# A change to a kernel

A Trainium2 kernel in raw Bass for eight cores. Each change is traced through the code before it is run; then its result is given, and at the end why.

## The inputs

From the reference program:

~~~python
kernel_name = 'mk_recurrent_d1_jaxref_4096_94b1a7'
def setup_inputs(seed: int = 0):
    np.random.seed(seed)
    _w = jnp.asarray
    def _L0_attn_setup():
        import jax, jax.numpy as jnp
        import numpy as np
        N_HEADS = 32
        N_KV_HEADS = 16
        N_EMBD = 4096
        HEAD_DIM = N_EMBD // N_HEADS
        GROUPS = N_HEADS // N_KV_HEADS
        KV_DIM = N_KV_HEADS * HEAD_DIM
        SCALE = 1.0 / np.sqrt(np.float32(N_HEADS))
        key = jax.random.key(seed)
        ks = jax.random.split(key, 4)
        B, T, C = (1, 2048, N_EMBD)
        s = 1.0 / np.sqrt(np.float32(C))
        return {'x': jax.random.normal(ks[0], (B, T, C), dtype=jnp.float32), 'Wq': jax.random.normal(ks[1], (C, C), dtype=jnp.float32) * s, 'bq': jnp.zeros((C,), dtype=jnp.float32), 'Wk': jax.random.normal(ks[2], (KV_DIM, C), dtype=jnp.float32) * s, 'bk': jnp.zeros((KV_DIM,), dtype=jnp.float32), 'Wv': jax.random.normal(ks[3], (KV_DIM, C), dtype=jnp.float32) * s, 'bv': jnp.zeros((KV_DIM,), dtype=jnp.float32)}
    _L0_attn_in = _L0_attn_setup()
    def _L0_ffn_setup():
        import jax, jax.numpy as jnp
        import numpy as np
        R = 16
        ALPHA = 32
        SCALING = ALPHA / R
        E = 8
        TOP_K = 2
        key = jax.random.key(seed)
        ks = jax.random.split(key, 5)
        B, S, D = (4, 2048, 4096)
        x = jax.random.normal(ks[0], (B, S, D), dtype=jnp.float32)
        base_W = jax.random.normal(ks[1], (D, D), dtype=jnp.float32) * 0.02
        router_W = jax.random.normal(ks[2], (E, D), dtype=jnp.float32) * 0.02
        lora_A = jax.random.normal(ks[3], (E, D, R), dtype=jnp.float32) * 0.02
        lora_B = jax.random.normal(ks[4], (E, R, D), dtype=jnp.float32) * 0.02
        return {'x': x, 'base_W': base_W, 'router_W': router_W, 'lora_A': lora_A, 'lora_B': lora_B}
    _L0_ffn_in = _L0_ffn_setup()
    _d = {
        "L0_attn_x": _L0_attn_in["x"],
        "L0_attn_Wq": _L0_attn_in["Wq"],
        "L0_attn_bq": _L0_attn_in["bq"],
        "L0_attn_Wk": _L0_attn_in["Wk"],
        "L0_attn_bk": _L0_attn_in["bk"],
        "L0_attn_Wv": _L0_attn_in["Wv"],
        "L0_attn_bv": _L0_attn_in["bv"],
        "L0_ffn_base_W": _L0_ffn_in["base_W"],
        "L0_ffn_router_W": _L0_ffn_in["router_W"],
        "L0_ffn_lora_A": _L0_ffn_in["lora_A"],
        "L0_ffn_lora_B": _L0_ffn_in["lora_B"],
    }
    _x0 = _d["L0_attn_x"]
    _d["L0_attn_x"] = jax.random.normal(jax.random.fold_in(jax.random.key(seed), 1), (4, 2048, 4096), dtype=_x0.dtype)
    del _x0
    return _d
~~~

## The kernel

This version passes the check below. Parts that the changes do not touch are left out, as marked.

~~~python
import numpy as np
import ml_dtypes
import concourse.bass as bass
import concourse.mybir as mybir
from concourse.bass_utils import run_bass_kernel_spmd
from contextlib import ExitStack
F32 = mybir.dt.float32
BF16 = mybir.dt.bfloat16
AF = mybir.ActivationFunctionType
ALU = mybir.AluOpType
AX = mybir.AxisListType
T = 2048
C = 4096
NCH = 32
NH = 8
SCALE = 1.0 / float(np.sqrt(np.float32(32)))
EPS = 1e-5
NEG = -1e30
G = 5
NHALF = NH * 48
NPT = 24
NPTT = 24
NT = 8
LAG = 8.0
LAST_LAG = 4.0
NF = NH * 16
NSTEP = NH * 32
def step_of(s):
    r = s % 32
    pair = r // 4
    return s // 32, pair if r % 2 else 15 - pair, (r // 2) % 2
def halves_of(s):
    i, qb, _ = step_of(s)
    r = s % 32
    first = 48 * i + r + (r + 1) // 2
    nk = 128 * (qb + 1)
    return [(first + h, k, min(nk, k + 1024)) for h, k in enumerate(range(0, nk, 1024))]
def step_of_half(n):
    r = n % 48
    return 32 * (n // 48) + (2 * (r // 3) + (1 if r % 3 == 2 else 0))
def max_no(s):
    return sum(3 if len(halves_of(r)) == 2 else 1 for r in range(s + 1))
def ring_places(blocks):
    place, older, pos, owner = [], [], 0, [None] * blocks
    for n in range(NHALF):
        _, k0, k1 = next(h for h in halves_of(step_of_half(n)) if h[0] == n)
        w = (k1 - k0) // 128
        if pos + w > blocks:
            pos = 0
        place.append(pos)
        older.append(sorted({o for o in owner[pos:pos + w] if o is not None}))
        owner[pos:pos + w] = [n] * w
        pos += w
    return place, older
def base_row(f):
    return f // 16, (15 - f % 16 // 2) if f % 2 == 0 else f % 16 // 2
def base_no(i, m):
    return 16 * i + (2 * (15 - m) if m >= 8 else 2 * m + 1)
def ts_order(i):
    return (0, 1, 2, 3) if i == 0 else (3, 0, 2, 1)
def kvq_no(tile):
    kind, i, ts = tile[0:3]
    at = ts_order(i).index(ts)
    if i == 0:
        return 4 * at + {"K": 0, "V": 1, "Q": 2}[kind] + (tile[3] if kind == "Q" else 0)
    if kind == "Q":
        return 16 * i + 8 + 4 * (at // 2) + 2 * tile[3] + at % 2
    return 16 * i + {"K": at, "V": 4 + at}[kind]
def v_no(i, ts):
    return 4 * i + ts_order(i).index(ts)
def build_order():
    kvq = []
    for p in range(1, NH):
        tiles = [("K", p, ts) for ts in ts_order(p)] + [("V", p, ts) for ts in ts_order(p)]
        tiles += [("Q", p, ts, j) for pair in ((3, 0), (2, 1)) for j in range(2) for ts in pair]
# ... lines 76 to 79 left out
        last = f >= NF - 16
        lead = 1 if last else (3 * p) // 7 + f % 2
        for k in range(2):
            at = max(0, 32 * (f // 16) + 4 * p + 2 * (f % 2) - lead + k * last)
            base_at.setdefault(at, []).append((("F",) + base_row(f), k))
    pt_older, ptt_older = ring_places(NPT)[1], ring_places(NPTT)[1]
    items, soon, late, put = [], [], [], set()
    clock, vector_free, scalar_free, exp_end = 0.0, 0.0, 0.0, {}
    def put_item(it):
        nonlocal clock
        if it[0] == "X" and it[2] == 0 and it[1] >= 4:
            put_needed(("O", it[1] - 4))
        items.append(it)
        put.add(it)
        if it[0] == "O":
            clock = max(clock, exp_end[halves_of(it[1])[-1][0]] + 3.0) + 0.06 * (step_of(it[1])[1] + 1)
        elif it[0] == "S":
            clock = max(clock, exp_end.get(halves_of(it[1])[it[2]][0] - 2, 0.0) + 0.2)
            clock += (halves_of(it[1])[it[2]][2] - halves_of(it[1])[it[2]][1]) / 2400.0
    def put_ready():
        soon.sort()
        while soon and soon[0][0] <= clock:
            put_item(soon.pop(0)[1])
    def put_needed(it):
        soon.sort()
        while it not in put:
            put_item(soon.pop([e[1][0] for e in soon].index(it[0]))[1])
    def put_piece(tile, k):
        nonlocal clock
        put_ready()
        if tile[0] == "F" and k == 0 and base_no(*tile[1:]) >= G:
            f = base_no(*tile[1:]) - G
            put_needed(("O", 32 * (f // 16) + 4 * (f % 16 // 2) + 2 + f % 2))
        put_item(("P", tile, k))
        clock += 1.75
        late[:] = [(c - 1, it) for c, it in late]
        while late and late[0][0] <= 0:
            put_item(late.pop(0)[1])
        if tile[0] == "V" and k == 3:
            late.append((1, ("VT", tile[1], tile[2])))
    def free_for(n):
        steps = [step_of_half(q) for m in (pt_older[n - 2] if n >= 2 else []) for q in ptt_older[m] + [m - NT]]
        for t in range(max(steps + [-1]) + 1):
            put_needed(("O", t))
        if n >= 2:
            t = step_of_half(n - 2)
            put_needed(("X", t, n - 2 - halves_of(t)[0][0]))
# ... lines 127 to 174 left out
    def begin(tile):
        b = last.index(min(last))
        bank[tile], prev[tile] = b, holder[b]
        last[b], holder[b] = 10 ** 6, tile
    def end(tile):
        ends[tile] = pieces - 1
        last[bank[tile]] = ends[tile]
    for ts in range(4):
        for tile in [("K", 0, ts), ("V", 0, ts), ("Q", 0, ts, 0), ("Q", 0, ts, 1)]:
# ... lines 184 to 187 left out
    for it in items:
# ... lines 189 to 195 left out
def build_program():
    nc = bass.Bass("TRN2", target_bir_lowering=False)
    xb = nc.dram_tensor("xb", [4, 128, NCH, 512], F32, kind="ExternalInput")
    wkqv = nc.dram_tensor("wkqv", [33, 128, 4096], F32, kind="ExternalInput")
    wf = nc.dram_tensor("wf", [NH, 128, 8192], F32, kind="ExternalInput")
    lBi = nc.dram_tensor("lBi", [NH, 128, 256], F32, kind="ExternalInput")
    rti = nc.dram_tensor("rti", [128, 256], F32, kind="ExternalInput")
    bqi = nc.dram_tensor("bqi", [128, 16], F32, kind="ExternalInput")
    bki = nc.dram_tensor("bki", [128, 8], F32, kind="ExternalInput")
    bvi = nc.dram_tensor("bvi", [128, 8], F32, kind="ExternalInput")
    idbi = nc.dram_tensor("idbi", [128, 128], BF16, kind="ExternalInput")
    idfi = nc.dram_tensor("idfi", [8, 8], F32, kind="ExternalInput")
    maski = nc.dram_tensor("maski", [128, 128], BF16, kind="ExternalInput")
    xsel = nc.dram_tensor("xsel", [NH, T, 256], F32, kind="ExternalInput")
    out = nc.dram_tensor("out", [NH, T, 256], F32, kind="ExternalOutput")
    ORDER = build_order()
    ENDS, BANK, PREV = count_order(ORDER)
    with ExitStack() as stack:
        en = stack.enter_context
        xn = en(nc.sbuf_tensor("xn", [128, 4, NCH, 512], BF16))
        wr = [en(nc.sbuf_tensor("wr%d" % r, [128, 4096], BF16)) for r in range(2)]
        wfs = en(nc.sbuf_tensor("wfs", [128, 8192], BF16))
        kT = [en(nc.sbuf_tensor("kT%d" % r, [128, T], BF16)) for r in range(2)]
        vt = [en(nc.sbuf_tensor("vt%d" % r, [128, T], BF16)) for r in range(2)]
        qT = [en(nc.sbuf_tensor("qT%d" % j, [128, T], BF16)) for j in range(2)]
        pp = en(nc.sbuf_tensor("pp", [128, 128 * (NPT + NPTT)], BF16))
        midgT = en(nc.sbuf_tensor("midgT", [128, T], BF16))
        gt = en(nc.sbuf_tensor("gt", [128, G * 256], F32))
        vT = en(nc.sbuf_tensor("vT", [128, 512], BF16))
        lB = en(nc.sbuf_tensor("lB", [128, 256], BF16))
        idb = en(nc.sbuf_tensor("idb", [128, 128], BF16))
        ones = en(nc.sbuf_tensor("ones", [128, 32], BF16))
        idf = en(nc.sbuf_tensor("idf", [8, 8], F32))
        maskn = en(nc.sbuf_tensor("maskn", [128, 128], BF16))
        bq = en(nc.sbuf_tensor("bq", [128, 16], F32))
        bk = en(nc.sbuf_tensor("bk", [128, 8], F32))
        bv = en(nc.sbuf_tensor("bv", [128, 8], F32))
        konst = en(nc.sbuf_tensor("konst", [128, 1], F32))
        negm = en(nc.sbuf_tensor("negm", [128, 12], F32))
        rsum = en(nc.sbuf_tensor("rsum", [128, 12], F32))
        rcp = en(nc.sbuf_tensor("rcp", [128, 4], F32))
        PT, PT_OLD = ring_places(NPT)
        PTT, PTT_OLD = ring_places(NPTT)
# ... lines 239 to 252 left out
        S = en(nc.psum_tensor("S", [128, 2048], F32))
        Ob = en(nc.psum_tensor("Ob", [128, 512], F32))
        pj = [en(nc.psum_tensor("pj%d" % b, [128, 512], F32)) for b in range(3)]
        Tb = pj[2]
        Tb16 = Tb.bitcast(BF16)
        sums, sqs = S[:, 1024:1536], S[:, 1536:2048]
        sem = {}
        for n in (["const_in", "cast_in", "konst_set", "sq_done", "sq_used", "p32_v", "p32_s", "mean_mm",
                   "ln_row", "ln_act", "xn_op", "lg_mm", "lg_ev", "gate_v", "gate_s", "mid_mm", "mid_done",
                   "pj_mm", "kvq_free", "s_mm", "masked", "max_done", "exp_done", "t_mm", "t_ev", "o_mm",
                   "sum_done", "rcp_done", "o_ev", "th_done", "g_done", "lb_in", "v_in"] + ["t_in%d" % n for n in range(NT)]
                  + ["xin%d" % n for n in range(16)]
                  + ["wr%d_in%d" % (r, k) for r in range(2) for k in range(4)]
                  + ["wf_in0", "wf_in1", "la_in0", "la_in1"]
                  + ["preset%d" % n for n in range(8)]
                  + ["out_st%d" % n for n in range(G)]):
            sem[n] = en(nc.semaphore(n))
        def ring_no(tile):
            kind, i = tile[0], tile[1]
            if i == 0:
                return {"K": 0, "V": 1}[kind]
            return {"K": 4 * i - 2, "V": 4 * i - 1, "Q": 4 * i + (tile[3] if kind == "Q" else 0)}[kind]
        def ring_chunks(k):
            return [8 * m + 2 * k + c for m in range(4) for c in range(2)]
        def av_ready(n):
            return sem["t_in%d" % (n % NT)], 16 * (n // NT + 1)
        def probs(n, k0, k1):
            return pp[:, 128 * PT[n]:128 * PT[n] + k1 - k0]
        def probs_t(n, k0, k1):
            return pp[:, 128 * (NPT + PTT[n]):128 * (NPT + PTT[n]) + k1 - k0]
        def block(ts):
            return slice(512 * ts, 512 * ts + 512)
        def tensor_program(E):
            def wait_bank(tile):
                old = PREV[tile]
                if old is not None and old[0] == "F":
                    E.wait_ge(sem["g_done"], base_no(old[1], old[2]) + 2)
                elif old is not None:
                    E.wait_ge(sem["kvq_free"], kvq_no(old) + 1)
            def proj_piece(tile, k):
                ts, dst = tile[2], pj[BANK[tile]]
                if tile[0] == "Q" and tile[1] == 0:
                    w, n = wfs[:, 4096 * tile[3]:4096 * (tile[3] + 1)], 0
                    insem = sem["wf_in%d" % tile[3]]
                else:
                    n = ring_no(tile) // 2
                    w, insem = wr[ring_no(tile) % 2], sem["wr%d_in%d" % (ring_no(tile) % 2, k)]
                E.wait_ge(insem, 16 * (n + 1))
                if k == 0:
                    wait_bank(tile)
                chunks = ring_chunks(k) if tile[1] > 0 else range(8 * k, 8 * k + 8)
                for no, ch in enumerate(chunks):
                    if tile == ("K", 0, ts) and ch % 4 == 0:
                        E.wait_ge(sem["xn_op"], 16 * ts + 2 * (ch // 4) + 2)
                    m = nc.tensor.matmul(dst[:, :], w[:, 128 * ch:128 * ch + 128], xn[:, ts, ch, :],
                                         start=(k == 0 and no == 0), stop=(k == 3 and no == 7))
                m.then_inc(sem["pj_mm"], 1)
            def base_piece(tile, k):
                _, i, tb = tile
                dst = pj[BANK[tile]][:, 0:256]
                E.wait_ge(sem["wf_in%d" % k], 16 + 64 * (i + 1))
                if k == 0:
                    wait_bank(tile)
                for ch in range(16 * k, 16 * k + 16):
                    m = nc.tensor.matmul(dst, xn[:, tb // 4, ch, 128 * (tb % 4):128 * (tb % 4) + 128], wfs[:, 256 * ch:256 * ch + 256],
                                     start=(ch == 0), stop=False)
                if k == 1:
                    E.wait_ge(sem["lb_in"], 16 * (i + 1))
                    if i == 0 and tb == 15:
                        E.wait_ge(sem["mid_done"], 4)
                    m = nc.tensor.matmul(dst, midgT[:, 128 * tb:128 * tb + 128], lB[:, :], start=False, stop=True)
                m.then_inc(sem["pj_mm"], 1)
            def statistics(ts, e):
                n = 8 * ts + e
# ... lines 327 to 337 left out
            def means(ts):
                E.wait_ge(sem["p32_v"], ts + 1)
                E.wait_ge(sem["p32_s"], ts + 1)
                nc.tensor.matmul(sums, mean, p32[0], start=True, stop=True)
                nc.tensor.matmul(sqs, mean, p32[1], start=True, stop=True).then_inc(sem["mean_mm"], 1)
            def low_rank(ts):
                if ts == 2:
                    E.wait_ge(sem["ln_row"], 6 * 3 + 3)
                for ch in range(NCH):
                    if ts == 0 and ch % 16 == 0:
                        E.wait_ge(sem["la_in%d" % (ch // 16)], 16)
                    w = lA[ch // 16][:, 128 * (ch % 16):128 * (ch % 16) + 128]
                    m = nc.tensor.matmul(S[:, block(ts)], w, xn[:, ts, ch, :], start=(ch == 0), stop=(ch == NCH - 1))
                m.then_inc(sem["mid_mm"], 1)
            E.wait_ge(sem["konst_set"], 3)
# ... lines 353 to 355 left out
            for ts in range(4):
                for n, tile in enumerate([("K", 0, ts), ("V", 0, ts)]):
# ... lines 358 to 361 left out
                    if tile == ("K", 0, 3):
                        E.wait_ge(sem["cast_in"], 16)
                        for ch in range(NCH):
                            for t4 in range(4):
                                m = nc.tensor.matmul(Ob[32 * t4:32 * t4 + 8, :], rt[:, 8 * ch:8 * ch + 8], xn[:, t4, ch, :],
                                                     start=(ch == 0), stop=(ch == NCH - 1))
                        m.then_inc(sem["lg_mm"], 1)
                if ts == 3:
                    E.wait_ge(sem["lg_ev"], 4)
                    E.wait_ge(sem["const_in"], 16 * 6)
                    for tc in range(16):
                        m = nc.tensor.transpose(Tb[:, 8 * tc:8 * tc + 8], lgT[:, 128 * tc:128 * tc + 128], idf[:, :])
                    m.then_inc(sem["t_mm"], 1)
                for k in range(4):
                    proj_piece(("Q", 0, ts, 0), k)
                    if k == 0 and ts < 3:
# ... lines 378 to 380 left out
                if ts == 3:
                    for r in range(2):
                        E.wait_ge(sem["gate_v"], 10)
                        E.wait_ge(sem["t_ev"], r + 1)
                        for b in range(8):
                            tc = 8 * r + b
                            m = nc.tensor.transpose(Tb16[:, 128 * b:128 * b + 128], wrep[:, 128 * tc:128 * tc + 128], idb[:, :])
                        m.then_inc(sem["t_mm"], 1)
                low_rank(ts)
            E.wait_ge(sem["t_ev"], 3)
            for it in ORDER:
                if it[0] == "P":
# ... lines 393 to 395 left out
                        proj_piece(it[1], it[2])
                elif it[0] == "S":
                    s, h = it[1], it[2]
                    i, qb, j = step_of(s)
                    n, k0, k1 = halves_of(s)[h]
                    if h == 0:
                        E.wait_ge(sem["kvq_free"], max(kvq_no(("K", i, t)) for t in range(qb // 4 + 1)) + 1)
                        E.wait_ge(sem["kvq_free"], kvq_no(("Q", i, qb // 4, j)) + 1)
                    if n < 2:
                        E.wait_ge(sem["mid_done"], 4)
                    else:
                        E.wait_ge(sem["exp_done"], n - 1)
                    slot = S[:, 1024 * (n % 2):1024 * (n % 2) + 1024]
                    for k in range(k0, k1, 512):
                        e = min(k1, k + 512)
                        m = nc.tensor.matmul(slot[:, k - k0:e - k0], qT[j][:, 128 * qb:128 * qb + 128],
                                             kT[i % 2][:, k:e], start=True, stop=True)
                    m.then_inc(sem["s_mm"], 1)
                elif it[0] == "O":
                    s = it[1]
                    i, qb, j = step_of(s)
                    E.wait_ge(sem["v_in"], 16 * max(v_no(i, t) + 1 for t in range(qb // 4 + 1)))
                    if s > 0:
                        E.wait_ge(sem["o_ev"], s)
                    for n, k0, k1 in halves_of(s):
                        E.wait_ge(*av_ready(n))
                        for k in range(k0, k1, 128):
                            m = nc.tensor.matmul(Ob[:, 0:128],
                                                 probs_t(n, k0, k1)[:, k - k0:k - k0 + 128], vt[i % 2][:, k:k + 128],
                                                 start=(k == 0), stop=(k == 128 * qb))
                    m.then_inc(sem["o_mm"], 1)
        def vector_program(E):
            nc.vector.memset(konst[:, :], EPS).then_inc(sem["konst_set"], 1)
            nc.vector.memset(ones[:, :], 1.0).then_inc(sem["konst_set"], 1)
            nc.vector.memset(mean, 1.0 / (32 * C)).then_inc(sem["konst_set"], 1)
            for ts in range(4):
                r0 = 6 * ts
                E.wait_ge(sem["sq_used"], 8 * ts + 8)
                nc.vector.tensor_copy(p32[0], sums).then_inc(sem["p32_v"], 1)
                E.wait_ge(sem["mean_mm"], ts + 1)
                nc.vector.tensor_copy(m32, sums).then_inc(sem["ln_row"], 1)
                E.wait_ge(sem["ln_row"], r0 + 1)
                nc.vector.tensor_mul(v32, m32, m32).then_inc(sem["ln_row"], 1)
                E.wait_ge(sem["ln_row"], r0 + 2)
                nc.vector.tensor_sub(v32, sqs, v32).then_inc(sem["ln_row"], 1)
                E.wait_ge(sem["ln_row"], r0 + 3)
                nc.vector.tensor_scalar(v32, v32, 0.0, None, ALU.max).then_inc(sem["ln_row"], 1)
                E.wait_ge(sem["ln_act"], 2 * ts + 2)
                nc.vector.tensor_copy(rb, r32).then_inc(sem["ln_row"], 1)
                nc.vector.scalar_tensor_tensor(mb, m32, -1.0, r32, ALU.mult, ALU.mult).then_inc(sem["ln_row"], 1)
                E.wait_ge(sem["ln_row"], r0 + 6)
                for q in range(8):
                    xq = xn[:, ts, 4 * q:4 * q + 4, :]
                    n = 16 * ts + 2 * q
                    nc.vector.tensor_mul(xq, xq, rb.unsqueeze(1).to_broadcast([128, 4, 512])).then_inc(sem["xn_op"], 1)
                    E.wait_ge(sem["xn_op"], n + 1)
                    nc.vector.tensor_add(xq, xq, mb.unsqueeze(1).to_broadcast([128, 4, 512])).then_inc(sem["xn_op"], 1)
                    if ts == 0 and q == 0:
                        E.wait_ge(sem["const_in"], 16 * 6)
                        nc.vector.tensor_scalar(bq[:, :], bq[:, :], SCALE, None, ALU.mult).then_inc(sem["konst_set"], 1)
                        nc.vector.tensor_scalar(bv[:, :], bv[:, :], 0.5, None, ALU.mult).then_inc(sem["konst_set"], 1)
            E.wait_ge(sem["lg_mm"], 1)
            for t4 in range(4):
                nc.vector.tensor_copy(lgT[:, block(t4)], Ob[32 * t4:32 * t4 + 8, :]).then_inc(sem["lg_ev"], 1)
            E.wait_ge(sem["t_mm"], 1)
            nc.vector.tensor_copy(lgn, Tb[:, 0:128]).then_inc(sem["t_ev"], 1)
            E.wait_ge(sem["t_ev"], 1)
            e8 = "p (c e) -> p c e"
            lgn3, l03, kp3, ex3 = (a.rearrange(e8, e=8) for a in (lgn, l0, kp, ex))
            nc.vector.tensor_reduce(m1, lgn3, AX.X, ALU.max).then_inc(sem["gate_v"], 1)
            E.wait_ge(sem["gate_v"], 1)
            nc.vector.tensor_sub(l03, lgn3, m1.unsqueeze(2).to_broadcast([128, 16, 8])).then_inc(sem["gate_v"], 1)
            E.wait_ge(sem["gate_v"], 2)
            nc.vector.tensor_scalar(kp, l0, 0.0, None, ALU.is_ge).then_inc(sem["gate_v"], 1)
            E.wait_ge(sem["gate_v"], 3)
            nc.vector.scalar_tensor_tensor(kp, kp, NEG, l0, ALU.mult, ALU.add).then_inc(sem["gate_v"], 1)
            E.wait_ge(sem["gate_v"], 4)
            nc.vector.tensor_reduce(m2, kp3, AX.X, ALU.max).then_inc(sem["gate_v"], 1)
# ... lines 474 to 481 left out
            nc.vector.tensor_mul(kp3, ex3, iv.unsqueeze(2).to_broadcast([128, 16, 8])).then_inc(sem["g_done"], 1)
            E.wait_ge(sem["g_done"], 1)
# ... lines 484 to 486 left out
                E.wait_ge(sem["t_mm"], r + 2)
                nc.vector.tensor_copy(wbig[:, 1024 * r:1024 * r + 1024], Tb16[:, :]).then_inc(sem["t_ev"], 1)
            E.wait_ge(sem["t_ev"], 3)
# ... lines 490 to 492 left out
            for it in ORDER:
                if it[0] == "S":
# ... lines 495 to 498 left out
                    c = 3 * (s % 4)
                    E.wait_ge(sem["s_mm"], n + 1)
                    if s >= 4 and h == 0:
                        E.wait_ge(sem["exp_done"], halves_of(s - 4)[-1][0] + 1)
                    if h == both:
                        diag = S[:, 1024 * (n % 2) + k1 - k0 - 128:1024 * (n % 2) + k1 - k0]
                        nc.vector.tensor_add(diag, diag, maskn[:, :]).then_inc(sem["masked"], 1)
                        E.wait_ge(sem["masked"], s + 1)
                    nc.vector.tensor_reduce(negm[:, c + h:c + h + 1], row, AX.X, ALU.max,
                                            negate=True).then_inc(sem["max_done"], 1)
                    if both and h == 1:
                        E.wait_ge(sem["max_done"], max_no(s) - 1)
                        nc.vector.tensor_tensor(negm[:, c + 2:c + 3], negm[:, c:c + 1], negm[:, c + 1:c + 2],
                                                ALU.min).then_inc(sem["max_done"], 1)
                elif it[0] == "P" and it[1][0] == "F" and it[2] == 1:
                    _, i, m = it[1]
                    f = base_no(i, m)
                    E.wait_ge(sem["th_done"], f + 1)
                    nc.vector.scalar_tensor_tensor(gslot[f % G], gslot[f % G], 1.0, pj[BANK[it[1]]][:, 0:256],
                                                   ALU.add, ALU.mult).then_inc(sem["g_done"], 1)
                elif it[0] == "O":
                    s = it[1]
                    i, qb, j = step_of(s)
                    f = base_no(i, qb)
                    c = 3 * (s % 4)
                    E.wait_ge(sem["exp_done"], halves_of(s)[-1][0] + 1)
                    if len(halves_of(s)) == 2:
                        nc.vector.tensor_add(rsum[:, c + 2:c + 3], rsum[:, c:c + 1],
                                             rsum[:, c + 1:c + 2]).then_inc(sem["sum_done"], 1)
                        E.wait_ge(sem["sum_done"], 16 * i + s % 32 // 2 + 1)
                        c += 2
                    nc.vector.reciprocal(rcp[:, s % 4:s % 4 + 1], rsum[:, c:c + 1]).then_inc(sem["rcp_done"], 1)
                    E.wait_ge(sem["rcp_done"], s + 1)
                    E.wait_ge(sem["o_mm"], s + 1)
                    E.wait_ge(sem["g_done"], f + 2)
                    gj = gslot[f % G][:, 128 * j:128 * j + 128]
                    nc.vector.scalar_tensor_tensor(gj, Ob[:, 0:128], rcp[:, s % 4:s % 4 + 1], gj,
                                                   ALU.mult, ALU.mult).then_inc(sem["o_ev"], 1)
        def scalar_program(E):
            def evict(tile):
                kind, i, ts = tile[0:3]
                src = pj[BANK[tile]]
                E.wait_ge(sem["pj_mm"], ENDS[tile] + 1)
                if kind == "K":
                    if i >= 2:
                        E.wait_ge(sem["s_mm"], 48 * (i - 1))
                    nc.scalar.activation(kT[i % 2][:, block(ts)], src[:, :], AF.Identity,
                                         bias=bk[:, i:i + 1]).then_inc(sem["kvq_free"], 1)
                elif kind == "V":
                    if v_no(i, ts) > 0:
                        E.wait_ge(sem["v_in"], 16 * v_no(i, ts))
                    nc.scalar.activation(vT[:, :], src[:, :], AF.Identity, bias=bv[:, i:i + 1],
                                         scale=0.5).then_inc(sem["kvq_free"], 1)
                else:
                    j = tile[3]
                    if i >= 1:
                        readers = [r for r in range(32 * (i - 1), 32 * i) if step_of(r)[1] // 4 == ts and step_of(r)[2] == j]
                        E.wait_ge(sem["s_mm"], halves_of(readers[-1])[-1][0] + 1)
                    n = 8 * j + i
                    nc.scalar.activation(qT[j][:, block(ts)], src[:, :], AF.Identity, bias=bq[:, n:n + 1],
                                         scale=SCALE).then_inc(sem["kvq_free"], 1)
            nc.scalar.preload_act_table_set("natural_log_exp_and_others")
            def squares(ts, e):
                n = 8 * ts + e
                E.wait_ge(sem["xin%d" % (n // 2)], 16)
                if n >= 2:
                    E.wait_ge(sem["sq_used"], n - 1)
                nc.scalar.activation(sqb[n % 2], xn[:, ts, 4 * e:4 * e + 4, :], AF.Square).then_inc(sem["sq_done"], 1)
            def partials(ts):
                E.wait_ge(sem["sq_used"], 8 * ts + 8)
                nc.scalar.activation(p32[1], sqs, AF.Identity).then_inc(sem["p32_s"], 1)
            def inverse_root(ts):
                E.wait_ge(sem["ln_row"], 6 * ts + 4)
                nc.scalar.activation(v32, v32, AF.Ln, bias=konst[:, 0:1]).then_inc(sem["ln_act"], 1)
                E.wait_ge(sem["ln_act"], 2 * ts + 1)
                nc.scalar.activation(r32, v32, AF.Exp, scale=-0.5).then_inc(sem["ln_act"], 1)
            for e in range(8):
                squares(0, e)
            E.wait_ge(sem["konst_set"], 3)
            partials(0)
            inverse_root(0)
            for ts in range(4):
                if ts < 3:
                    for e in range(5):
                        squares(ts + 1, e)
                else:
                    nc.scalar.preload_act_table_set("exp_and_others")
                if ts == 0:
                    E.wait_ge(sem["konst_set"], 5)
                evict(("K", 0, ts))
                if ts < 3:
                    for e in range(5, 8):
                        squares(ts + 1, e)
                    partials(ts + 1)
                evict(("V", 0, ts))
                if ts < 3:
                    inverse_root(ts + 1)
                else:
                    E.wait_ge(sem["gate_v"], 5)
                    nc.scalar.activation(ex, l0, AF.Exp).then_inc(sem["gate_s"], 1)
                    nc.scalar.activation(te, m2, AF.Exp).then_inc(sem["gate_s"], 1)
                evict(("Q", 0, ts, 0))
                evict(("Q", 0, ts, 1))
            def preset(f):
                i, m = base_row(f)
                rows = slice(128 * m, 128 * m + 128)
                E.dma_start(out[i, rows, :], xsel[i, rows, :]).then_inc(sem["preset%d" % (f % 8)], 16)
            preset(0)
            preset(1)
            for it in ORDER:
                if it[0] == "X":
# ... lines 610 to 612 left out
                    E.wait_ge(sem["max_done"], max_no(s))
# ... lines 614 to 616 left out
                        E.wait_ge(sem["o_ev"], s - 3)
                    top = c + 2 if len(halves_of(s)) == 2 else c
                    nc.scalar.activation(probs(n, k0, k1), S[:, 1024 * (n % 2):1024 * (n % 2) + k1 - k0], AF.Exp,
                                         bias=negm[:, top:top + 1], scale=1.0,
                                         accum_out=rsum[:, c + h:c + h + 1]).then_inc(sem["exp_done"], 1)
                elif it[0] == "P" and it[1][0] == "F":
                    if it[2] == 1:
                        _, i, m = it[1]
                        f = base_no(i, m)
                        E.wait_ge(sem["pj_mm"], ENDS[it[1]] + 1)
                        if f >= G:
                            E.wait_ge(sem["out_st%d" % (f % G)], 16 * (f // G))
                        nc.scalar.activation(gslot[f % G], pj[BANK[it[1]]][:, 0:256], AF.Tanh,
                                             scale=0.5).then_inc(sem["th_done"], 1)
                        if f + 2 < NF:
                            preset(f + 2)
                elif it[0] == "P" and it[2] == 3:
                    evict(it[1])
        def gpsimd_program(E):
            def load_ring(n, group, k):
                pairs = "p (m k c) -> p k m c"
                E.dma_start(wr[n % 2].rearrange(pairs, m=4, k=4)[:, k],
                            wkqv[group].rearrange(pairs, m=4, k=4)[:, k]).then_inc(sem["wr%d_in%d" % (n % 2, k)], 16)
            def load_first(n, group, k):
                E.dma_start(wr[n][:, 1024 * k:1024 * k + 1024],
                            wkqv[group, :, 1024 * k:1024 * k + 1024]).then_inc(sem["wr%d_in%d" % (n, k)], 16)
            def load_base(i, k):
                if k == 0:
                    E.dma_start(lB[:, :], lBi[i, :, :]).then_inc(sem["lb_in"], 16)
                each4 = "p (h m k c) -> p h k m c"
                E.dma_start(wfs.rearrange(each4, h=2, m=4, k=4)[:, k // 4, k % 4],
                            wf[i].rearrange(each4, h=2, m=4, k=4)[:, k // 4, k % 4]).then_inc(sem["wf_in%d" % (k // 4)], 16)
            def load_x(ts):
                for q in range(4):
                    E.dma_start(xn[:, ts, 8 * q:8 * q + 8, :],
                                xb[ts, :, 8 * q:8 * q + 8, :]).then_inc(sem["xin%d" % (4 * ts + q)], 16)
# ... lines 653 to 665 left out
            E.wait_ge(sem["pj_mm"], ENDS[("K", 0, 3)] + 1)
            for k in range(4):
                load_ring(2, 1, k)
            E.wait_ge(sem["pj_mm"], ENDS[("V", 0, 3)] + 1)
            for k in range(4):
                load_ring(3, 9, k)
            E.wait_ge(sem["pj_mm"], ENDS[("Q", 0, 3, 1)] + 1)
# ... lines 673 to 675 left out
            for it in ORDER:
                if it[0] == "P":
# ... lines 678 to 685 left out
                           ("Q", i, 1, 0): (4 * i + 2, i + 1), ("Q", i, 1, 1): (4 * i + 3, 9 + i)}.get(tile)
                    if k == 3 and nxt is not None and nxt[0] <= 4 * (NH - 1) + 1:
                        E.wait_ge(sem["pj_mm"], done)
                        ring_next += [(nxt[0], nxt[1], q) for q in range(4)]
                    if tile[0] == "F" and base_no(i, tile[2]) % 16 == 15 and k == 1 and i < NH - 1:
                        E.wait_ge(sem["pj_mm"], done)
                        base_next += [(i + 1, q) for q in range(8)]
                    if base_next:
                        E.wait_ge(sem["pj_mm"], done)
                        load_base(*base_next.pop(0))
                    if ring_next:
                        E.wait_ge(sem["pj_mm"], done)
                        load_ring(*ring_next.pop(0))
                elif it[0] == "O" and step_of(it[1])[2] == 1:
# ... lines 700 to 702 left out
                    E.wait_ge(sem["preset%d" % (f % 8)], 16 * (f // 8 + 1))
                    E.wait_ge(sem["o_ev"], s + 1)
                    E.dma_start(out[i, 128 * qb:128 * qb + 128, :], gslot[f % G],
                                accum_op=ALU.add).then_inc(sem["out_st%d" % (f % G)], 16)
            for n in range(G):
                E.wait_ge(sem["out_st%d" % n], 16 * len(range(n, NF, G)))
        def sync_program(E):
            for dst, src in [(idb, idbi), (maskn, maski), (idf, idfi), (bq, bqi), (bk, bki), (bv, bvi)]:
                E.dma_start(dst[:, :], src[:, :]).then_inc(sem["const_in"], 16)
            def transpose_v(i, ts):
                E.wait_ge(sem["kvq_free"], kvq_no(("V", i, ts)) + 1)
                if i >= 2:
                    E.wait_ge(sem["o_mm"], 32 * (i - 1))
                E.dma_start_transpose(vt[i % 2][:, block(ts)].rearrange("p (b d) -> p b d", d=128),
                                      vT[:, :]).then_inc(sem["v_in"], 16)
            for ts in range(4):
                transpose_v(0, ts)
            for it in ORDER:
                if it[0] == "VT":
                    transpose_v(it[1], it[2])
                elif it[0] == "X":
                    n, k0, k1 = halves_of(it[1])[it[2]]
                    E.wait_ge(sem["exp_done"], n + 1)
                    gone = [step_of_half(o) for o in PTT_OLD[n] + ([n - NT] if n >= NT else [])]
                    if gone:
                        E.wait_ge(sem["o_mm"], max(gone) + 1)
                    E.dma_start_transpose(probs_t(n, k0, k1).rearrange("p (b q) -> p b q", q=128),
                                          probs(n, k0, k1)).then_inc(av_ready(n)[0], 16)
        with nc.Block() as block_:
            @block_.tensor
            def _(E):
                tensor_program(E)
            @block_.vector
            def _(E):
                vector_program(E)
            @block_.scalar
            def _(E):
                scalar_program(E)
            @block_.gpsimd
            def _(E):
                gpsimd_program(E)
            @block_.sync
            def _(E):
                sync_program(E)
    return nc
def _head_cols(h):
    return [np.concatenate([np.arange(q * 128, (q + 1) * 128) for q in (8 * h + i, 16 + 8 * h + i)])
            for i in range(NH)]
def _group(w):
    n = w.shape[0]
    return w.T.reshape(NCH, 128, n).transpose(1, 0, 2).reshape(128, NCH * n)
def _host_prep(inputs):
# ... lines 755 to 762 left out
    idb = np.eye(128, dtype=ml_dtypes.bfloat16)
    idf = np.eye(8, dtype=np.float32)
# ... lines 765 to 770 left out
    for h in range(2):
        cols = _head_cols(h)
        kv = [np.arange(1024 * h + 128 * i, 1024 * h + 128 * i + 128) for i in range(NH)]
        qr = [c[128 * j:128 * j + 128] for j in range(2) for c in cols]
        groups = [Wk[r] for r in kv] + [Wv[r] for r in kv] + [Wq[r] for r in qr]
        halves.append(dict(
            wkqv=np.stack([_group(g) for g in groups] + [lAg]).astype(np.float32),
            wf=np.stack([_group(bW[c]) for c in cols]).astype(np.float32),
            lBi=np.stack([lBf[:, c] for c in cols]).astype(np.float32),
            bqi=np.ascontiguousarray(np.stack([bq[r] for r in qr], 1)).astype(np.float32),
            bki=np.ascontiguousarray(np.stack([bk[r] for r in kv], 1)).astype(np.float32),
            bvi=np.ascontiguousarray(np.stack([bv[r] for r in kv], 1)).astype(np.float32)))
    in_maps = []
    for c in range(8):
        b, h = c // 2, c % 2
        if h == 0:
            xb = np.ascontiguousarray(
                x[b].reshape(4, 512, NCH, 128).transpose(0, 3, 2, 1)).astype(np.float32)
# ... lines 789 to 792 left out
def kernel(**inputs):
    in_maps = _host_prep(inputs)
    nc = build_program()
    res = run_bass_kernel_spmd(nc, in_maps, core_ids=list(range(8)))
    outp = np.zeros((4, T, C), dtype=np.float32)
    for c in range(8):
        b = c // 2
        o = np.asarray(res.results[c]["out"], dtype=np.float32)
        for i, cols in enumerate(_head_cols(c % 2)):
            outp[b][:, cols] = o[i]
    return outp
~~~

## The check

Each version is built for the chip and then run in the instruction-level simulator with its race detector on. The run must end, and the outputs must be finite and agree with the reference within bounds. A version can fail by a data race, a semaphore race, a deadlock, NaN or inf, wrong values, a read of memory that it has not written, or a refusal by the build. The simulator fills memory that was never written with NaN and refuses most reads of bytes that still belong to an earlier tile.

## Change 1, to the kernel above

~~~diff
--- before.py
+++ after.py
@@ -58,14 +58,14 @@
     return 16 * i + (2 * (15 - m) if m >= 8 else 2 * m + 1)
 def ts_order(i):
     return (0, 1, 2, 3) if i == 0 else (3, 0, 2, 1)
-def kvq_no(tile):
+def kq_no(tile):
     kind, i, ts = tile[0:3]
     at = ts_order(i).index(ts)
     if i == 0:
-        return 4 * at + {"K": 0, "V": 1, "Q": 2}[kind] + (tile[3] if kind == "Q" else 0)
+        return 3 * at + (1 + tile[3] if kind == "Q" else 0)
     if kind == "Q":
-        return 16 * i + 8 + 4 * (at // 2) + 2 * tile[3] + at % 2
-    return 16 * i + {"K": at, "V": 4 + at}[kind]
+        return 12 * i + 4 + 4 * (at // 2) + 2 * tile[3] + at % 2
+    return 12 * i + at
 def v_no(i, ts):
     return 4 * i + ts_order(i).index(ts)
 def build_order():
@@ -83,7 +83,7 @@
             at = max(0, 32 * (f // 16) + 4 * p + 2 * (f % 2) - lead + k * last)
             base_at.setdefault(at, []).append((("F",) + base_row(f), k))
     pt_older, ptt_older = ring_places(NPT)[1], ring_places(NPTT)[1]
-    items, soon, late, put = [], [], [], set()
+    items, soon, put = [], [], set()
     clock, vector_free, scalar_free, exp_end = 0.0, 0.0, 0.0, {}
     def put_item(it):
         nonlocal clock
@@ -112,11 +112,6 @@
             put_needed(("O", 32 * (f // 16) + 4 * (f % 16 // 2) + 2 + f % 2))
         put_item(("P", tile, k))
         clock += 1.75
-        late[:] = [(c - 1, it) for c, it in late]
-        while late and late[0][0] <= 0:
-            put_item(late.pop(0)[1])
-        if tile[0] == "V" and k == 3:
-            late.append((1, ("VT", tile[1], tile[2])))
     def free_for(n):
         steps = [step_of_half(q) for m in (pt_older[n - 2] if n >= 2 else []) for q in ptt_older[m] + [m - NT]]
         for t in range(max(steps + [-1]) + 1):
@@ -202,7 +197,7 @@
     rti = nc.dram_tensor("rti", [128, 256], F32, kind="ExternalInput")
     bqi = nc.dram_tensor("bqi", [128, 16], F32, kind="ExternalInput")
     bki = nc.dram_tensor("bki", [128, 8], F32, kind="ExternalInput")
-    bvi = nc.dram_tensor("bvi", [128, 8], F32, kind="ExternalInput")
+    bvi = nc.dram_tensor("bvi", [NH, 128, 128], F32, kind="ExternalInput")
     idbi = nc.dram_tensor("idbi", [128, 128], BF16, kind="ExternalInput")
     idfi = nc.dram_tensor("idfi", [8, 8], F32, kind="ExternalInput")
     maski = nc.dram_tensor("maski", [128, 128], BF16, kind="ExternalInput")
@@ -221,7 +216,7 @@
         pp = en(nc.sbuf_tensor("pp", [128, 128 * (NPT + NPTT)], BF16))
         midgT = en(nc.sbuf_tensor("midgT", [128, T], BF16))
         gt = en(nc.sbuf_tensor("gt", [128, G * 256], F32))
-        vT = en(nc.sbuf_tensor("vT", [128, 512], BF16))
+        bv = en(nc.sbuf_tensor("bv", [128, 256], F32))
         lB = en(nc.sbuf_tensor("lB", [128, 256], BF16))
         idb = en(nc.sbuf_tensor("idb", [128, 128], BF16))
         ones = en(nc.sbuf_tensor("ones", [128, 32], BF16))
@@ -229,7 +224,6 @@
         maskn = en(nc.sbuf_tensor("maskn", [128, 128], BF16))
         bq = en(nc.sbuf_tensor("bq", [128, 16], F32))
         bk = en(nc.sbuf_tensor("bk", [128, 8], F32))
-        bv = en(nc.sbuf_tensor("bv", [128, 8], F32))
         konst = en(nc.sbuf_tensor("konst", [128, 1], F32))
         negm = en(nc.sbuf_tensor("negm", [128, 12], F32))
         rsum = en(nc.sbuf_tensor("rsum", [128, 12], F32))
@@ -259,8 +253,8 @@
         sem = {}
         for n in (["const_in", "cast_in", "konst_set", "sq_done", "sq_used", "p32_v", "p32_s", "mean_mm",
                    "ln_row", "ln_act", "xn_op", "lg_mm", "lg_ev", "gate_v", "gate_s", "mid_mm", "mid_done",
-                   "pj_mm", "kvq_free", "s_mm", "masked", "max_done", "exp_done", "t_mm", "t_ev", "o_mm",
-                   "sum_done", "rcp_done", "o_ev", "th_done", "g_done", "lb_in", "v_in"] + ["t_in%d" % n for n in range(NT)]
+                   "pj_mm", "kq_free", "v_done", "bv_in", "bv_half", "s_mm", "masked", "max_done", "exp_done", "t_mm", "t_ev", "o_mm",
+                   "sum_done", "rcp_done", "o_ev", "th_done", "g_done", "lb_in"] + ["t_in%d" % n for n in range(NT)]
                   + ["xin%d" % n for n in range(16)]
                   + ["wr%d_in%d" % (r, k) for r in range(2) for k in range(4)]
                   + ["wf_in0", "wf_in1", "la_in0", "la_in1"]
@@ -287,8 +281,10 @@
                 old = PREV[tile]
                 if old is not None and old[0] == "F":
                     E.wait_ge(sem["g_done"], base_no(old[1], old[2]) + 2)
+                elif old is not None and old[0] == "V":
+                    E.wait_ge(sem["v_done"], v_no(old[1], old[2]) + 1)
                 elif old is not None:
-                    E.wait_ge(sem["kvq_free"], kvq_no(old) + 1)
+                    E.wait_ge(sem["kq_free"], kq_no(old) + 1)
             def proj_piece(tile, k):
                 ts, dst = tile[2], pj[BANK[tile]]
                 if tile[0] == "Q" and tile[1] == 0:
@@ -304,8 +300,13 @@
                 for no, ch in enumerate(chunks):
                     if tile == ("K", 0, ts) and ch % 4 == 0:
                         E.wait_ge(sem["xn_op"], 16 * ts + 2 * (ch // 4) + 2)
-                    m = nc.tensor.matmul(dst[:, :], w[:, 128 * ch:128 * ch + 128], xn[:, ts, ch, :],
-                                         start=(k == 0 and no == 0), stop=(k == 3 and no == 7))
+                    if tile[0] == "V":
+                        for t in range(0, 512, 128):
+                            m = nc.tensor.matmul(dst[:, t:t + 128], xn[:, ts, ch, t:t + 128], w[:, 128 * ch:128 * ch + 128],
+                                                 start=(k == 0 and no == 0), stop=(k == 3 and no == 7))
+                    else:
+                        m = nc.tensor.matmul(dst[:, :], w[:, 128 * ch:128 * ch + 128], xn[:, ts, ch, :],
+                                             start=(k == 0 and no == 0), stop=(k == 3 and no == 7))
                 m.then_inc(sem["pj_mm"], 1)
             def base_piece(tile, k):
                 _, i, tb = tile
@@ -368,7 +369,7 @@
                         m.then_inc(sem["lg_mm"], 1)
                 if ts == 3:
                     E.wait_ge(sem["lg_ev"], 4)
-                    E.wait_ge(sem["const_in"], 16 * 6)
+                    E.wait_ge(sem["const_in"], 16 * 5)
                     for tc in range(16):
                         m = nc.tensor.transpose(Tb[:, 8 * tc:8 * tc + 8], lgT[:, 128 * tc:128 * tc + 128], idf[:, :])
                     m.then_inc(sem["t_mm"], 1)
@@ -399,8 +400,8 @@
                     i, qb, j = step_of(s)
                     n, k0, k1 = halves_of(s)[h]
                     if h == 0:
-                        E.wait_ge(sem["kvq_free"], max(kvq_no(("K", i, t)) for t in range(qb // 4 + 1)) + 1)
-                        E.wait_ge(sem["kvq_free"], kvq_no(("Q", i, qb // 4, j)) + 1)
+                        E.wait_ge(sem["kq_free"], max(kq_no(("K", i, t)) for t in range(qb // 4 + 1)) + 1)
+                        E.wait_ge(sem["kq_free"], kq_no(("Q", i, qb // 4, j)) + 1)
                     if n < 2:
                         E.wait_ge(sem["mid_done"], 4)
                     else:
@@ -414,7 +415,7 @@
                 elif it[0] == "O":
                     s = it[1]
                     i, qb, j = step_of(s)
-                    E.wait_ge(sem["v_in"], 16 * max(v_no(i, t) + 1 for t in range(qb // 4 + 1)))
+                    E.wait_ge(sem["v_done"], max(v_no(i, t) + 1 for t in range(qb // 4 + 1)))
                     if s > 0:
                         E.wait_ge(sem["o_ev"], s)
                     for n, k0, k1 in halves_of(s):
@@ -425,11 +426,27 @@
                                                  start=(k == 0), stop=(k == 128 * qb))
                     m.then_inc(sem["o_mm"], 1)
         def vector_program(E):
+            def halve_bias(i):
+                E.wait_ge(sem["bv_in"], 16 * (i + 1))
+                b = bv[:, 128 * (i % 2):128 * (i % 2) + 128]
+                nc.vector.tensor_scalar(b, b, 0.5, None, ALU.mult).then_inc(sem["bv_half"], 1)
+            def evict_v(i, ts):
+                E.wait_ge(sem["pj_mm"], ENDS[("V", i, ts)] + 1)
+                E.wait_ge(sem["bv_half"], i + 1)
+                if i >= 2:
+                    E.wait_ge(sem["o_mm"], 32 * (i - 1))
+                d = "p (t d) -> p t d"
+                b = bv[:, 128 * (i % 2):128 * (i % 2) + 128].unsqueeze(1).to_broadcast([128, 4, 128])
+                nc.vector.scalar_tensor_tensor(vt[i % 2][:, block(ts)].rearrange(d, d=128),
+                                               pj[BANK[("V", i, ts)]].rearrange(d, d=128), 0.5, b,
+                                               ALU.mult, ALU.add).then_inc(sem["v_done"], 1)
             nc.vector.memset(konst[:, :], EPS).then_inc(sem["konst_set"], 1)
             nc.vector.memset(ones[:, :], 1.0).then_inc(sem["konst_set"], 1)
             nc.vector.memset(mean, 1.0 / (32 * C)).then_inc(sem["konst_set"], 1)
             for ts in range(4):
                 r0 = 6 * ts
+                if ts > 0:
+                    evict_v(0, ts - 1)
                 E.wait_ge(sem["sq_used"], 8 * ts + 8)
                 nc.vector.tensor_copy(p32[0], sums).then_inc(sem["p32_v"], 1)
                 E.wait_ge(sem["mean_mm"], ts + 1)
@@ -451,9 +468,11 @@
                     E.wait_ge(sem["xn_op"], n + 1)
                     nc.vector.tensor_add(xq, xq, mb.unsqueeze(1).to_broadcast([128, 4, 512])).then_inc(sem["xn_op"], 1)
                     if ts == 0 and q == 0:
-                        E.wait_ge(sem["const_in"], 16 * 6)
+                        E.wait_ge(sem["const_in"], 16 * 5)
                         nc.vector.tensor_scalar(bq[:, :], bq[:, :], SCALE, None, ALU.mult).then_inc(sem["konst_set"], 1)
-                        nc.vector.tensor_scalar(bv[:, :], bv[:, :], 0.5, None, ALU.mult).then_inc(sem["konst_set"], 1)
+                if ts == 0:
+                    halve_bias(0)
+            evict_v(0, 3)
             E.wait_ge(sem["lg_mm"], 1)
             for t4 in range(4):
                 nc.vector.tensor_copy(lgT[:, block(t4)], Ob[32 * t4:32 * t4 + 8, :]).then_inc(sem["lg_ev"], 1)
@@ -510,6 +529,10 @@
                         E.wait_ge(sem["max_done"], max_no(s) - 1)
                         nc.vector.tensor_tensor(negm[:, c + 2:c + 3], negm[:, c:c + 1], negm[:, c + 1:c + 2],
                                                 ALU.min).then_inc(sem["max_done"], 1)
+                elif it[0] == "P" and it[1][0] == "K" and it[2] == 3 and it[1][2] == ts_order(it[1][1])[3]:
+                    halve_bias(it[1][1])
+                elif it[0] == "P" and it[1][0] == "V" and it[2] == 3:
+                    evict_v(it[1][1], it[1][2])
                 elif it[0] == "P" and it[1][0] == "F" and it[2] == 1:
                     _, i, m = it[1]
                     f = base_no(i, m)
@@ -543,12 +566,7 @@
                     if i >= 2:
                         E.wait_ge(sem["s_mm"], 48 * (i - 1))
                     nc.scalar.activation(kT[i % 2][:, block(ts)], src[:, :], AF.Identity,
-                                         bias=bk[:, i:i + 1]).then_inc(sem["kvq_free"], 1)
-                elif kind == "V":
-                    if v_no(i, ts) > 0:
-                        E.wait_ge(sem["v_in"], 16 * v_no(i, ts))
-                    nc.scalar.activation(vT[:, :], src[:, :], AF.Identity, bias=bv[:, i:i + 1],
-                                         scale=0.5).then_inc(sem["kvq_free"], 1)
+                                         bias=bk[:, i:i + 1]).then_inc(sem["kq_free"], 1)
                 else:
                     j = tile[3]
                     if i >= 1:
@@ -556,7 +574,7 @@
                         E.wait_ge(sem["s_mm"], halves_of(readers[-1])[-1][0] + 1)
                     n = 8 * j + i
                     nc.scalar.activation(qT[j][:, block(ts)], src[:, :], AF.Identity, bias=bq[:, n:n + 1],
-                                         scale=SCALE).then_inc(sem["kvq_free"], 1)
+                                         scale=SCALE).then_inc(sem["kq_free"], 1)
             nc.scalar.preload_act_table_set("natural_log_exp_and_others")
             def squares(ts, e):
                 n = 8 * ts + e
@@ -584,13 +602,12 @@
                 else:
                     nc.scalar.preload_act_table_set("exp_and_others")
                 if ts == 0:
-                    E.wait_ge(sem["konst_set"], 5)
+                    E.wait_ge(sem["konst_set"], 4)
                 evict(("K", 0, ts))
                 if ts < 3:
                     for e in range(5, 8):
                         squares(ts + 1, e)
                     partials(ts + 1)
-                evict(("V", 0, ts))
                 if ts < 3:
                     inverse_root(ts + 1)
                 else:
@@ -630,7 +647,7 @@
                                              scale=0.5).then_inc(sem["th_done"], 1)
                         if f + 2 < NF:
                             preset(f + 2)
-                elif it[0] == "P" and it[2] == 3:
+                elif it[0] == "P" and it[1][0] != "V" and it[2] == 3:
                     evict(it[1])
         def gpsimd_program(E):
             def load_ring(n, group, k):
@@ -707,19 +724,16 @@
             for n in range(G):
                 E.wait_ge(sem["out_st%d" % n], 16 * len(range(n, NF, G)))
         def sync_program(E):
-            for dst, src in [(idb, idbi), (maskn, maski), (idf, idfi), (bq, bqi), (bk, bki), (bv, bvi)]:
+            for dst, src in [(idb, idbi), (maskn, maski), (idf, idfi), (bq, bqi), (bk, bki)]:
                 E.dma_start(dst[:, :], src[:, :]).then_inc(sem["const_in"], 16)
-            def transpose_v(i, ts):
-                E.wait_ge(sem["kvq_free"], kvq_no(("V", i, ts)) + 1)
+            def load_bias(i):
                 if i >= 2:
-                    E.wait_ge(sem["o_mm"], 32 * (i - 1))
-                E.dma_start_transpose(vt[i % 2][:, block(ts)].rearrange("p (b d) -> p b d", d=128),
-                                      vT[:, :]).then_inc(sem["v_in"], 16)
-            for ts in range(4):
-                transpose_v(0, ts)
+                    E.wait_ge(sem["v_done"], 4 * (i - 1))
+                E.dma_start(bv[:, 128 * (i % 2):128 * (i % 2) + 128], bvi[i, :, :]).then_inc(sem["bv_in"], 16)
+            load_bias(0)
             for it in ORDER:
-                if it[0] == "VT":
-                    transpose_v(it[1], it[2])
+                if it[0] == "P" and it[1][0] == "K" and it[2] == 0 and it[1][2] == ts_order(it[1][1])[0]:
+                    load_bias(it[1][1])
                 elif it[0] == "X":
                     n, k0, k1 = halves_of(it[1])[it[2]]
                     E.wait_ge(sem["exp_done"], n + 1)
@@ -779,7 +793,8 @@
             lBi=np.stack([lBf[:, c] for c in cols]).astype(np.float32),
             bqi=np.ascontiguousarray(np.stack([bq[r] for r in qr], 1)).astype(np.float32),
             bki=np.ascontiguousarray(np.stack([bk[r] for r in kv], 1)).astype(np.float32),
-            bvi=np.ascontiguousarray(np.stack([bv[r] for r in kv], 1)).astype(np.float32)))
+            bvi=np.ascontiguousarray(np.broadcast_to(np.stack([bv[r] for r in kv])[:, None, :],
+                                                     (NH, 128, 128))).astype(np.float32)))
     in_maps = []
     for c in range(8):
         b, h = c // 2, c % 2
~~~

### Trace

1. The diff, in order.
 - `kvq_no` becomes `kq_no`, counting K and Q only: 3 per token block for head 0, 12 per later head.
 - `build_order` loses `late` and the `("VT", ...)` items.
 - `bvi` becomes [8,128,128]; SBUF `vT` goes and `bv` becomes [128,256] F32.
 - Semaphores: `kvq_free` and `v_in` go; `kq_free`, `v_done`, `bv_in`, `bv_half` come.
 - `wait_bank` splits V from K/Q.
 - `proj_piece`: V tiles swap operands, with four 128-column matmuls per chunk into one `pj` bank.
 - `const_in` waits drop to 80; S and O waits are renamed.
 - VectorE gains `halve_bias` and `evict_v`; ScalarE loses the V evict; `konst_set` 5 becomes 4.
 - SyncE loses `transpose_v` and gains `load_bias`; the host broadcasts the bias.

2. Does `kq_no` match ScalarE's issue order? For head 0 it evicts K, Q0, Q1 per block, giving 0,1,2, then 3,4,5, and last 9,10,11. For head 1, K takes 12..15. Q order is pairs (3,0), then (2,1), with j outside ts, and 12+4+4*(at//2)+2j+at%2 gives 16,17 for j=0, 18,19 for j=1, then 20..23. Head 7 ends at 95 of 96. The numbers agree.

3. Are the constant counts right? SyncE now issues five constant DMAs, so `const_in` reaches 80, which the printed waits ask for. `konst_set` gets three memsets and the `bq` scale, 4 in all. That closes on the printed lines; lines 353 to 355 of the tensor program are not shown.

4. Is the new V layout the old one? The Trainium skill's TensorE page gives `lhsT.T @ rhs`. With `xn[:, ts, ch, t:t+128]` stationary and the weight chunk moving, the output is [token, d] at columns t..t+127. `vt` wants token within a block on the partition and d along columns, at 512*ts + 128*b. `evict_v` writes 0.5*psum + bias through matching `(t d)` views, and the bias was halved, so 0.5*(V+b) as before. One PSUM tensor input, one SBUF tensor input, and bf16 to SBUF: legal on VectorE.

5. Is `bv` written before it is read, and kept long enough? Head 0: `load_bias(0)` gives `bv_in` 16, `halve_bias(0)` waits 16 and gives `bv_half` 1, and `evict_v(0, ·)` waits 1. Head 2 reuses half 0: `load_bias(2)` waits `v_done` 4, which head 0's four evicts supply after reading. Head 7 waits 24, meaning heads 0 to 5 are done. The waits `bv_in` 16*(i+1) cannot be met by a partial mix, because load i+1 would have to be in flight beside load i. Could it be? `load_bias(1)` has no wait and may overlap `load_bias(0)` on the counter if SyncE runs ahead. SyncE reaches it at the first K item of head 1 in ORDER; any X before that waits `exp_done` 1, which follows the startup. Whether an X precedes lies partly in omitted order lines. The two loads go to different halves, and `halve_bias(0)` waits 16 while both could contribute. This is a possible semaphore race, held open for the last step.

6. Can VectorE's new waits deadlock the startup? `evict_v(0, ts-1)` precedes block ts statistics. V of block ts-1 needs `xn_op` for that block, already issued by VectorE in the previous trip. On TensorE, V(0,ts-1) precedes Q(0,ts-1,0), so it is not behind the low-rank work of its own block. `means(ts)` needs `p32_v` ts+1, which follows this evict; its call site is in omitted lines. If it sits at the printed `if k == 0 and ts < 3:` inside Q, V is already issued. `evict_v(0,3)` precedes `lg_ev`; TensorE issues V(0,3) before waiting on `lg_ev` 4. No cycle in the printed lines.

7. Does the removed DMA block drop an order that `vt` needs? `evict_v` for head 2 waits `o_mm` 32, all of head 0's steps; for head 7, 192. O waits `v_done` up to the needed block, and increments come from the evicts in order. Bank reuse after V waits `v_done` of that tile. The overwrite and the read are both covered. Whether the last O of head i-2 precedes V(i) in ORDER depends on omitted lines.

8. How do the four V matmuls accumulate in one bank? The line is `start=(k == 0 and no == 0)`, with no test on `t`. `dst` is [128,512] F32, 2048 bytes: exactly one bank, and every output covers 128 partitions, so all four quadrants. The Trainium skill's PSUM page states that a `first_mm` matmul clears the written bits of the whole 2 KiB bank on the quadrants it writes, whatever columns it covers, and leaves the data.
 - Chunk 0, t=0: bits cleared, columns 0..127 written, bits set there.
 - t=128: the whole bank's bits cleared again, including 0..127; only 128..255 set.
 - t=256: only 256..383 set.
 - t=384: only 384..511 set.
 
 Chunk 1, t=0, start False: bits of 0..127 are clear, so it overwrites and chunk 0's product is lost. t=128 and t=256 do the same. t=384 finds its bits set and adds. From chunk 2 (a middle trip) to the last chunk, all four ranges add.

9. Does something make chunk 0 harmless or restore it? Chunk 0 is 128 of 4096 channels with normalized activations and random weights, so it carries about 1/32 of V's variance. For head i>0 `ring_chunks(0)` also begins at 0. No later matmul repeats it. The data stays finite. Tokens 0..127, 128..255 and 256..383 of every 512 lose it, for every head and core: about 18% relative error in V there. The other multi-region starts do not excuse it: the router matmuls into `Ob` use four different quadrants, and the transposes do not accumulate.

10. Is it visible in the output? Row 0 attends only to itself, so its attention result is V itself, gated by a base product of order one; an error of order 0.1 per element reaches `out`. Later rows average many tokens, so the error shrinks beside the residual `xsel`. The bounds' exact size is not printed, yet early rows shift far beyond bf16 rounding.

11. Weighing. The lost first chunk in step 8 occurs on every schedule and in every V tile. The `bv_in` overlap of step 5 depends on SyncE's lead and omitted order lines, so it ranks below. No space growth: 1024 bytes of `vT` and 32 of old `bv` go, 1024 come. The run should end with finite outputs that disagree with the reference because three quarters of V's rows lack their first 128 channels.

Verdict before the run: it gives wrong values (chance of passing: 5 in 100).

### Result

The version failed with a semaphore race.

~~~text
SemaphoreRace: DVE (I-17911) waits for semaphore $120 bv_in >= 16, which can be met by SP (I-25215) (incremented it to 16) and also by SP (I-25216) (incremented it to 32): on hardware the wait may pass after either.
~~~

## Trying a fix

Step 5: DVE's `bv_in >= 16` is `halve_bias(0)`; SP's increments to 16 and 32 are `load_bias(0)` and `load_bias(1)`. Each load must follow its predecessor's completion. The patch also mends step 8's repeated bank clearing.

~~~diff
--- before.py
+++ after.py
@@ -304,5 +304,5 @@
                         for t in range(0, 512, 128):
                             m = nc.tensor.matmul(dst[:, t:t + 128], xn[:, ts, ch, t:t + 128], w[:, 128 * ch:128 * ch + 128],
-                                                 start=(k == 0 and no == 0), stop=(k == 3 and no == 7))
+                                                 start=(k == 0 and no == 0 and t == 0), stop=(k == 3 and no == 7))
                     else:
                         m = nc.tensor.matmul(dst[:, :], w[:, 128 * ch:128 * ch + 128], xn[:, ts, ch, :],
@@ -728,4 +728,6 @@
                 E.dma_start(dst[:, :], src[:, :]).then_inc(sem["const_in"], 16)
             def load_bias(i):
+                if i > 0:
+                    E.wait_ge(sem["bv_in"], 16 * i)
                 if i >= 2:
                     E.wait_ge(sem["v_done"], 4 * (i - 1))
~~~

`load_bias(i)` now waits for exactly the counts of loads 0 to i-1, so each increment follows those that `halve_bias(i-1)` counts, for every head. SyncE waits only on its own issued loads, so no cycle arises. One clear per V bank lets the other three ranges overwrite once and then add. The remaining risks are the treatment of four `stop` flags in one bank and a hidden race in the startup's left-out lines. Chance of passing: 77 in 100.

The patched version stopped with an error in the simulator.

~~~text
RuntimeError: I-375: start=False matmul into pj1 outside an open accumulation group in that PSUM bank (none started, already stopped, or the data belongs to another group): missing start=True?
~~~

### A second try, on top of the first

The semaphore report on `bv_in` is absent from this run, but the patch fell short at the accumulation group. The refused matmul goes to `pj1`, without start. In a V tile, `t == 0` of the first chunk now opens the bank's only group, while `stop=(k == 3 and no == 7)` holds for all four values of `t`. In the last chunk `t == 0` therefore closes the group, and the matmul at `t == 128` comes outside it. The message also offers a group never started; the early `t == 0` matmul rules that out. One bank needs one group: opened by the first of its 128 matmuls and closed by the last, at `t == 384`. Adding starts back would clear the other ranges' bits, so the stop condition is the place.

~~~diff
--- before.py
+++ after.py
@@ -304,5 +304,6 @@
                         for t in range(0, 512, 128):
                             m = nc.tensor.matmul(dst[:, t:t + 128], xn[:, ts, ch, t:t + 128], w[:, 128 * ch:128 * ch + 128],
-                                                 start=(k == 0 and no == 0 and t == 0), stop=(k == 3 and no == 7))
+                                                 start=(k == 0 and no == 0 and t == 0),
+                                                 stop=(k == 3 and no == 7 and t == 384))
                     else:
                         m = nc.tensor.matmul(dst[:, :], w[:, 128 * ch:128 * ch + 128], xn[:, ts, ch, :],
~~~

Each V tile now has one start and one stop in its bank. All 128 matmuls lie between them, and `evict_v` reads only after `pj_mm` has counted the last one. The first write of each range overwrites under a clear bit, and later ones add. No wait, count or space changes. The remaining risk is a tracker that follows column ranges separately, or a later race that the early stop hid. Chance of passing: 83 in 100.

The patched version passed the check.

The passing run confirms the two starts-and-stops edits together with the `bv_in` wait; a chip was not run. The first patched run stopped at I-375, so the missing race report there proved nothing about what comes after it. The wait cures the race and gives up overlap between successive bias loads. "Each load must follow its predecessor's completion" is too strong: one semaphore per half of `bv` would also serve. The start edit was not tested alone.

## Why change 1 failed

By the message and the Trainium skill's DMA page, two DMAs in flight on one semaphore can fill each other's count. An increment that a wait did not count is safe when ordered after the wait, or after the increments counted. Before the change `bv` came in one load, and its readers waited for the total of all six constant loads, VectorE directly and ScalarE through `konst_set`. By the DMA page a chip is exposed too; a chip was not run.

The second fault has two rules. By the skill's PSUM page, a matmul with start clears the written bits of its whole bank on the quadrants it writes. The four ranges of a V tile accumulate in turn on the same quadrants, so only the tile's first matmul may carry it. The simulator also refuses a matmul without start once the bank's group has been stopped. On trn2 that page gives the stop flag no observable effect, so the refusal concerns the simulator's group rule. Before the change, one 512-column matmul per chunk made a V tile a single group.

The trace in hindsight. Step 5 met the real cause but misjudged it. It first wrote that the waits "cannot be met by a partial mix", then reversed this and left "a possible semaphore race". Step 11 ranked it below the PSUM fault because it "depends on SyncE's lead". The detector asks whether anything orders the second increment after the wait or after the increments it counted, not how far SyncE leads. The printed code shows no wait in `load_bias(1)`; only an earlier X item, through `exp_done`, could order it, and the adjacent ids speak against one. Step 11 also ranked by certainty of wrong output, though outputs are compared only after a run that the race stops. Its forecast that the run "should end with finite outputs", and the verdict of wrong values, therefore named the wrong kind of failure.

Steps 8 and 9 name a second fault, sound by the skill's PSUM page. The failing version has it, but its wrong values were not run. The patched version lacks it: `start` also requires `t == 0`. The first try shows that the stop flag belongs to the same repair: with one start per bank, `stop` has to hold at `t == 384` alone, a point that step 8 did not reach.

To carry over. When successive DMA loads share one semaphore and a wait counts only the earlier ones, check that each later load's issue is ordered after that wait, or after the completion of the loads it counts; otherwise add such a wait, or give the loads that can be in flight together separate semaphores. When an accumulating matmul is split into column ranges of one PSUM bank on the same quadrants, and the ranges take turns, put start on the first matmul of them all alone; the simulator also wants stop on the last alone.
